# A change to a kernel

A Trainium2 kernel in Tile. Each change is traced through the code before it is run; then its result is given, and at the end why.

## The inputs

From the reference program:

~~~python
kernel_name = 'mk_sandwich_d2_jaxref_r8_b8f403'
~~~

The reference program's inputs, by name, type and shape:

~~~text
L0_attn_x: float32 [4, 1024, 128]
L0_attn_W_in: float32 [512, 128]
L0_attn_conv_w: float32 [256, 1, 3]
L0_attn_conv_b: float32 [256]
L0_attn_W_xproj: float32 [40, 256]
L0_attn_W_dt: float32 [256, 8]
L0_attn_b_dt: float32 [256]
L0_attn_A_log: float32 [256, 16]
L0_attn_D: float32 [256]
L0_attn_W_out: float32 [128, 256]
L0_ffn_gate_w: float32 [8, 128]
L0_ffn_W1: float32 [8, 128, 512]
L0_ffn_b1: float32 [8, 512]
L0_ffn_W2: float32 [8, 512, 128]
L0_ffn_b2: float32 [8, 128]
L0_ffn_sW1: float32 [128, 512]
L0_ffn_sb1: float32 [512]
L0_ffn_sW2: float32 [512, 128]
L0_ffn_sb2: float32 [128]
L1_attn_Wq: float32 [128, 512]
L1_attn_Wkv: float32 [128, 1024]
L1_attn_Wout: float32 [512, 128]
L1_attn_lambda_q1: float32 [32]
L1_attn_lambda_k1: float32 [32]
L1_attn_lambda_q2: float32 [32]
L1_attn_lambda_k2: float32 [32]
L1_attn_gamma: float32 [64]
L1_ffn_ln1_w: float32 [128]
L1_ffn_ln1_b: float32 [128]
L1_ffn_ln2_w: float32 [128]
L1_ffn_ln2_b: float32 [128]
L1_ffn_smha_sim: float32 [128, 8]
L1_ffn_smha_gates: float32 [8]
L1_ffn_q_proj: float32 [8, 128, 128]
L1_ffn_k_proj: float32 [8, 128, 128]
L1_ffn_v_proj: float32 [8, 128, 128]
L1_ffn_o_proj: float32 [8, 128, 128]
L1_ffn_moe_sim: float32 [128, 8]
L1_ffn_moe_gates: float32 [8]
L1_ffn_w1: float32 [8, 128, 128]
L1_ffn_w2: float32 [8, 128, 128]
~~~

## The kernel

This version passes the check below. Parts that the changes do not touch are left out, as marked.

~~~python
import math
from contextlib import ExitStack
import concourse.bass as bass
import concourse.tile as tile
from concourse import mybir
from concourse._compat import with_exitstack
from concourse.masks import make_causal_mask, make_identity
F32 = mybir.dt.float32
AF = mybir.ActivationFunctionType
ALU = mybir.AluOpType
AX = mybir.AxisListType
PSUM = bass.MemoryType.PSUM
DRAM = bass.MemoryType.DRAM
P = 128
B, T, C = 4, 1024, 128
NB = T // P
HALF = 512
# ... lines 18 to 20 left out
E, FF = 8, 512
NK = FF // P
H, HD = 8, 32
LAMBDA_INIT = 0.8 - 0.6 * math.exp(-0.3 * 1)
RMS_EPS = 1e-8
LAG = 3
QG = 2
V_CW, V_CB, V_BDT, V_D, V_A = 0, 3, 4, 5, 6
NV = V_A + NS
def bc(ap, shape):
    return ap.unsqueeze(len(shape) - 1).to_broadcast(shape)
@with_exitstack
def model_kernel(ctx: ExitStack, tc: tile.TileContext, a: dict, out: bass.AP):
    nc = tc.nc
    const = ctx.enter_context(tc.tile_pool(name="const", bufs=1))
    small = ctx.enter_context(tc.tile_pool(name="small", bufs=3))
    x_d = a["x"].rearrange("b (n p) c -> b p n c", p=P)
    out_d = out.rearrange("b (n p) c -> b p n c", p=P)
    xs = [const.tile([P, NB, C], F32, name=f"x{b}") for b in range(B)]
# ... lines 40 to 61 left out
    ident = const.tile([P, P], F32, name="ident")
    make_identity(nc, ident)
    eps = const.tile([P, 1], F32, name="eps")
    nc.vector.memset(eps, LN_EPS)
    before = const.tile([P, E, E], F32, name="before")
# ... lines 67 to 69 left out
    def ln_stats(src, n):
        st = small.tile([P, NB, 6], F32, name="ln_st")
        mv = small.tile([P, NB, 2], F32, name="ln_mv")
# ... lines 73 to 77 left out
        rs = small.tile([P, NB], F32, name="ln_rs")
        nc.vector.reciprocal(rs[:, 0:n], sd[:, 0:n])
        return mv, rs
    def layernorm(dst, src, n):
        mv, rs = ln_stats(src, n)
        for i in range(n):
            nc.vector.tensor_scalar(
                dst[:, i, :], src[:, i, :], mv[:, i, 0:1], rs[:, i : i + 1], ALU.subtract, ALU.mult
            )
    def add_layernorm(dst, src, n, pool):
        y = pool.tile([P, n, C], F32, name="ln_y")
        layernorm(y, src, n)
        nc.vector.tensor_tensor(dst, dst, y, ALU.add)
    def transpose_blocks(dst, src, n, pool, tag):
        for g in range(0, n, 4):
            ps = pool.tile([P, HALF], F32, name="tr_ps", tag=tag)
            m = min(4, n - g)
            for i in range(m):
                nc.tensor.transpose(ps[:, i * P : (i + 1) * P], src[:, g + i, :], ident)
            nc.scalar.copy(dst[:, g * P : (g + m) * P], ps[:, 0 : m * P])
# ... lines 98 to 122 left out
    f1 = tc.alloc_tile_pool(name="f1", bufs=1, side="right")
    f2 = tc.alloc_tile_pool(name="f2", bufs=2, side="right")
    with ExitStack() as ph:
        ps = ph.enter_context(tc.tile_pool(name="l0_ps", bufs=2, space=PSUM))
        ps_y = ph.enter_context(tc.tile_pool(name="m_psy", bufs=1, space=PSUM))
        ps_h = ph.enter_context(tc.tile_pool(name="f_psh", bufs=2, space=PSUM))
        ps_e = ph.enter_context(tc.tile_pool(name="f_pse", bufs=1, space=PSUM))
        ps_s = ph.enter_context(tc.tile_pool(name="m_pss", bufs=1, space=PSUM))
# ... lines 131 to 136 left out
        def mamba(p1, p2, p3):
            xnTs = {}
            def front(b, h):
                if h == 0:
                    xn = p1.tile([P, NB, C], F32, name="m_xn")
# ... lines 142 to 145 left out
                    transpose_blocks(xnTs[b][:, 1 : T + 1], xn, NB, ps, "l0")
                xnT, t0 = xnTs[b], h * HALF
                uc = p2.tile([P, 2, HALF], F32, name="m_uc")
                zs = p2.tile([P, 2, HALF], F32, name="m_zs")
                for j in range(2):
                    pp = ps.tile([P, HALF], F32, name="m_pp", tag="l0")
                    for k in range(3):
                        nc.tensor.matmul(
                            pp, w_u[:, k, j * P : (j + 1) * P], xnT[:, t0 + k : t0 + k + HALF], start=k == 0, stop=k == 2
                        )
                    pin(nc.scalar.activation(uc[:, j, :], pp, AF.Silu, bias=vec[:, j, V_CB : V_CB + 1]))
                for j in range(2):
                    pp = ps.tile([P, HALF], F32, name="m_pp", tag="l0")
                    nc.tensor.matmul(
                        pp, w_in[:, DE + j * P : DE + (j + 1) * P], xnT[:, t0 + 1 : t0 + 1 + HALF], start=True, stop=True
                    )
                    pin(nc.scalar.activation(zs[:, j, :], pp, AF.Silu))
                proj = p2.tile([NPROJ, HALF], F32, name="m_proj")
                pp = ps.tile([P, HALF], F32, name="m_pp", tag="l0")
                for j in range(2):
                    nc.tensor.matmul(pp[0:NPROJ, :], w_x[:, j, :], uc[:, j, :], start=j == 0, stop=j == 1)
                nc.scalar.copy(proj, pp[0:NPROJ, :])
                bc_d = dr.tile([NPROJ, HALF], F32, name="m_bcd")
                nc.sync.dma_start(bc_d, proj)
                delta = p2.tile([P, 2, HALF], F32, name="m_delta")
                du = p2.tile([P, 2, HALF], F32, name="m_du")
# ... lines 172 to 174 left out
                for j in range(2):
                    bdt = vec[:, j, V_BDT : V_BDT + 1]
                    pp = ps.tile([P, HALF], F32, name="m_pp", tag="l0")
                    nc.tensor.matmul(pp, w_dt[:, j * P : (j + 1) * P], proj[0:DTR, :], start=True, stop=True)
                    nc.scalar.activation(ex[:, j, :], pp, AF.Abs, bias=bdt)
                    nc.vector.tensor_scalar(delta[:, j, :], pp, bdt, 0.0, ALU.add, ALU.max)
                pin(nc.scalar.activation(ex, ex, AF.Exp, scale=-1.0))
                pin(nc.scalar.activation(lg, ex, AF.Ln, bias=1.0))
                nc.gpsimd.tensor_scalar(ro, ex, 1.0, -1.0, ALU.add, ALU.add)
                nc.gpsimd.tensor_tensor(ex, ex, ro, ALU.subtract)
                nc.vector.tensor_tensor(delta, delta, lg, ALU.add)
                nc.vector.tensor_tensor(delta, delta, ex, ALU.add)
                nc.vector.tensor_tensor(du, delta, uc, ALU.mult)
                return uc, zs, bc_d, delta, du
            ready = front(0, 0)
            yield 30
            for g in range(2 * B):
                b, h = g // 2, g % 2
                uc, zs, bc_d, delta, du = ready
                if h == 0:
                    state = p2.tile([P, 2, NS], F32, name="m_state")
                y_ps = [ps_y.tile([P, HALF], F32, name=f"m_y{j}") for j in range(2)]
                for n in range(NS):
# ... lines 198 to 201 left out
                    for j in range(2):
                        da = p3.tile([P, HALF], F32, name="m_da", bufs=6)
                        pin(nc.scalar.activation(da, delta[:, j, :], AF.Exp, scale=neg_a[:, j, n : n + 1]))
                        hb = p3.tile([P, HALF], F32, name="m_hb", bufs=6)
                        nc.gpsimd.tensor_tensor(hb, du[:, j, :], bt, ALU.mult)
                        hh = ps_s.tile([P, HALF], F32, name="m_hh")
                        nc.vector.tensor_tensor_scan(
                            hh, da, hb, 0.0 if h == 0 else state[:, j, n : n + 1], ALU.mult, ALU.add
                        )
                        if h == 0:
                            nc.vector.tensor_copy(state[:, j, n : n + 1], hh[:, HALF - 1 : HALF])
                        nc.vector.tensor_tensor(hb, hh, ct, ALU.mult)
                        nc.tensor.matmul(y_ps[j], ident, hb, start=n == 0, stop=n == NS - 1)
                    yield 5.2
                    if n == NS - 7 and g + 1 < 2 * B:
                        ready = front((g + 1) // 2, (g + 1) % 2)
                        yield 8
                y = uc
                for j in range(2):
                    nc.vector.scalar_tensor_tensor(
                        y[:, j, :], uc[:, j, :], vec[:, j, V_D : V_D + 1], y_ps[j], ALU.mult, ALU.add
                    )
                nc.vector.tensor_tensor(y, y, zs, ALU.mult)
                po = ps.tile([P, 4, C], F32, name="m_po", tag="l0")
# ... lines 226 to 232 stand in the diff
            xn = f2.tile([P, 4, C], F32, name="f_xn")
            layernorm(xn, xh, 4)
            xnT = f2.tile([P, HALF], F32, name="f_xnT")
            transpose_blocks(xnT, xn, 4, ps, "l0")
            lg = ps.tile([P, 4, E], F32, name="f_lg", tag="l0")
            for i in range(4):
                nc.tensor.matmul(lg[:, i, :], xnT[:, i * P : (i + 1) * P], gate_w, start=True, stop=True)
            mx = f1.tile([P, 4], F32, name="f_mx")
            nc.vector.tensor_reduce(mx, lg, AX.X, ALU.max)
            pr = f1.tile([P, 4, E], F32, name="f_pr")
            nc.vector.tensor_tensor(pr, lg, bc(mx, [P, 4, E]), ALU.subtract)
            pin(nc.scalar.activation(pr, pr, AF.Exp))
            s2 = f1.tile([P, 4, E], F32, name="f_s2")
            top2(s2, pr, 4, f1)
            nc.vector.tensor_tensor(pr, pr, s2, ALU.mult)
            comb = f1.tile([P, 4, E + 1], F32, name="f_comb")
            nc.vector.memset(comb[:, :, E : E + 1], 1.0)
            normalized(comb[:, :, 0:E], pr, 4, f1)
            combT = f2.tile([E + 1, HALF], F32, name="f_combT")
            tp = ps.tile([P, HALF], F32, name="f_ct", tag="l0")
            for i in range(4):
                nc.tensor.transpose(tp[0 : E + 1, i * P : (i + 1) * P], comb[:, i, :], ident)
            nc.scalar.copy(combT, tp[0 : E + 1, :])
            cb_d = dr.tile([E, HALF], F32, name="f_cbd")
            nc.sync.dma_start(cb_d, combT[0:E, :])
            yield 10
            def up(e):
                ht = f2.tile([P, NK, HALF], F32, name="f_ht")
                for k in range(NK):
                    hp = ps_h.tile([P, HALF], F32, name="f_hp")
                    nc.tensor.matmul(hp, w1[:, e, k * P : (k + 1) * P], xnT, start=True, stop=True)
                    i = e * NK + k
                    pin(nc.scalar.activation(ht[:, k, :], hp, AF.Gelu, bias=b1[:, i : i + 1]))
# ... lines 266 to 268 left out
            ht = up(E)
            for i, e in enumerate(order):
                nxt = up(order[i + 1]) if e < E - 1 or e == E else None
                yp = ps_e.tile([P, HALF], F32, name="f_yp")
                if e == E:
                    nc.tensor.matmul(yp, b2, combT, start=True, stop=False)
                for k in range(NK):
                    nc.tensor.matmul(yp, w2[:, e, k, :], ht[:, k, :], start=k == 0 and e < E, stop=k == NK - 1)
                if e == E:
                    nc.scalar.copy(acc, yp)
                else:
                    cb = f2.tile([P, HALF], F32, name="f_cb")
                    nc.sync.dma_start(cb, cb_d[e, :].partition_broadcast(P))
                    nc.vector.tensor_tensor(cb, yp, cb, ALU.mult)
                    nc.gpsimd.tensor_tensor(acc, acc, cb, ALU.add)
                ht = nxt
                yield 10
# ... lines 286 to 292 stand in the diff
                if running is None and ready:
                    running = experts(*ready.pop(0))
                    at_f = max(at_f, at_m)
                if running is not None and at_f <= at_m:
                    took = next(running, None)
                    if took is None:
                        running = None
                    else:
                        at_f += took
                    continue
                took = next(m, "end")
                if took == "end":
                    break
                if took is None:
                    ready.append(halves.pop(0))
                else:
                    at_m += took
            return running, ready
        halves = [(b, h) for b in range(B) for h in range(2)]
# ... lines 312 to 316 left out
        wb = ctx.enter_context(tc.tile_pool(name="wb", bufs=1, reuse_waits="tile"))
        w_q = load(wb, "w_q", [P, 2 * H * HD], a["w_q"], nc.sync)
        w_kv = load(wb, "w_kv", [P, 4 * H * HD], a["w_kv"], nc.sync)
        w_out = load(wb, "w_out", [P, 4, C], a["w_out"].rearrange("(k p) c -> p k c", p=P), nc.sync)
        lams = load(wb, "lams", [P, 4, HD], a["lams"].partition_broadcast(P).rearrange("p (k d) -> p k d", k=4), nc.sync)
        gam = load(wb, "gam", [P, 1], a["gam"].unsqueeze(1), nc.sync)
        lnw = load(wb, "lnw", [P, 4, C], a["lnw"].partition_broadcast(P).rearrange("p (k d) -> p k d", k=4), nc.sync)
        sims = load(wb, "sims", [P, 2 * E], a["sims"], nc.sync)
        gates = load(wb, "gates", [P, 2 * E], a["gates"].partition_broadcast(P), nc.sync)
        ew = {}
        for nm in ("q_proj", "k_proj", "v_proj", "o_proj", "e_w1", "e_w2"):
            ew[nm] = load(wb, nm, [P, E, P], a[nm].rearrange("e c h -> c e h"), nc.sync)
        for _ in running or ():
            pass
        for bh in ready:
            for _ in experts(*bh):
                pass
    f2.release()
    f1.release()
    wa.release()
    with ExitStack() as ph:
        p1 = ph.enter_context(tc.tile_pool(name="d1", bufs=1))
        p2 = ph.enter_context(tc.tile_pool(name="d2", bufs=2))
# ... lines 340 to 345 stand in the diff
        nc.vector.tensor_reduce(le, lm, AX.X, ALU.add)
        nc.scalar.activation(le, le, AF.Exp)
        nlam = p1.tile([P, 1], F32, name="d_nlam")
        nc.vector.tensor_tensor(nlam, le[:, 1:2], le[:, 0:1], ALU.subtract)
# ... lines 350 to 386 stand in the diff
                                g = slice((2 * s + c) * HD, (2 * s + c + 1) * HD)
                                if nm == "q":
# ... lines 389 to 517 stand in the diff
        ps = ph.enter_context(tc.tile_pool(name="r_ps", bufs=3, space=PSUM))
        ps_y = ph.enter_context(tc.tile_pool(name="r_psy", bufs=1, space=PSUM))
        ps_2 = ph.enter_context(tc.tile_pool(name="r_ps2", bufs=2, space=PSUM))
        causal = p1.tile([P, P], F32, name="causal")
        make_causal_mask(nc, causal, mask_val=-3.0e38)
        ones = p1.tile([P, P], F32, name="ones")
        nc.vector.memset(ones, 1.0)
        sq = p1.tile([P, 2 * E], F32, name="r_sq")
        nc.vector.tensor_tensor(sq, sims, sims, ALU.mult)
        cs = ps.tile([P, 2 * E], F32, name="r_cs", tag="rps")
        nc.tensor.matmul(cs, ones, sq, start=True, stop=True)
        nc.scalar.activation(sq, cs, AF.Sqrt)
        nc.vector.tensor_scalar_max(sq, sq, 1e-12)
        rq = p1.tile([P, 2 * E], F32, name="r_rq")
        nc.vector.reciprocal(rq, sq)
        simn = p1.tile([P, 2 * E], F32, name="r_simn")
        nc.vector.tensor_tensor(simn, sims, rq, ALU.mult)
        nc.scalar.activation(gates, gates, AF.Sigmoid)
        sel4 = p1.tile([P, E, P], F32, name="sel4")
        for g in range(4):
            rows = slice(g * 32, (g + 1) * 32)
            nc.vector.tensor_copy(sel4[rows, :, :], bc(ident[rows, g * 32 : g * 32 + E], [32, E, P]))
        def spread_rows(w, nm, bufs):
            wT = p1.tile([P, T], F32, name=nm, bufs=bufs)
            for g in range(2):
                tp = ps.tile([P, HALF], F32, name="r_tw", tag="rps")
                for i in range(4):
                    nc.tensor.transpose(tp[:, i * P : (i + 1) * P], w[:, g * 4 + i, :, :].rearrange("p a c -> p (a c)"), ident)
                nc.scalar.copy(wT[:, g * HALF : (g + 1) * HALF], tp)
            return wT
        def spread(wT, e, h):
            out = ps_2.tile([P, 2, HALF], F32, name="r_bp", tag="rps2")
            for j in range(2):
                g = (e % 4 + j) * 32
                nc.tensor.matmul(
                    out[:, j, :],
                    sel4[g : g + 32, e + j, :],
                    wT[g : g + 32, h * HALF : (h + 1) * HALF],
                    start=True,
                    stop=True,
                )
            return out
        def weighted(src, wT, h, nm):
            ts = [p1.tile([P, 4, HALF], F32, name=nm, bufs=2) for _ in range(2)]
            for e in range(0, E, 2):
                bp = spread(wT, e, h)
                nc.vector.tensor_tensor(
                    ts[e // 4][:, e % 4 : e % 4 + 2, :], bp, src.unsqueeze(1).to_broadcast([P, 2, HALF]), ALU.mult
                )
            return ts
        def affine(t, k):
            for o, op in ((0, ALU.mult), (1, ALU.add)):
                w = lnw[:, k + o, :].unsqueeze(1).to_broadcast([P, NB, C])
                nc.vector.tensor_tensor(t, t, w, op)
        def gating(rw, nT, n, k):
            sq = p2.tile([P, NB, C], F32, name="g_sq", tag="r_pt")
            nc.scalar.activation(sq, n, AF.Square)
            nn = p1.tile([P, NB], F32, name="g_nn")
            nc.vector.tensor_reduce(nn, sq, AX.X, ALU.add)
            nc.scalar.activation(nn, nn, AF.Sqrt)
            nc.vector.tensor_scalar_max(nn, nn, 1e-12)
            rn = p1.tile([P, NB], F32, name="g_rn")
            nc.vector.reciprocal(rn, nn)
            lp = ps.tile([P, NB, E], F32, name="g_lp", tag="rps")
# ... lines 582 to 584 left out
            nc.vector.tensor_tensor(l, lp, bc(rn, [P, NB, E]), ALU.mult)
            nc.vector.tensor_tensor(l, l, gates[:, k * E : (k + 1) * E].unsqueeze(1).to_broadcast([P, NB, E]), ALU.subtract)
# ... lines 587 to 589 left out
            nc.vector.tensor_reduce(no, on, AX.X, ALU.max)
# ... lines 591 to 593 left out
            nc.vector.tensor_tensor(t2, t2, bc(no, [P, NB, E]), ALU.mult)
            nc.vector.tensor_tensor(on, on, t2, ALU.max)
            nc.vector.tensor_scalar_max(l, l, 0.0)
            nc.scalar.activation(l, l, AF.Exp)
# ... lines 598 to 604 left out
        def batch(b):
# ... lines 606 to 617 left out
            wT = spread_rows(rw, "r_wT", 2)
            yield 11
            qkv = {nm: p1.tile([P, T], F32, name=f"r_{nm}", bufs=1 if nm == "v_proj" else 2) for nm in ("q_proj", "k_proj", "v_proj")}
            for h in range(2):
                cols = slice(h * HALF, (h + 1) * HALF)
                ns = weighted(nT[:, cols], wT, h, "r_ns")
                yield 3
                for nm in ("q_proj", "k_proj", "v_proj"):
                    pp = ps.tile([P, HALF], F32, name="r_pp", tag="rps")
                    for e in range(E):
                        nc.tensor.matmul(pp, ew[nm][:, e, :], ns[e // 4][:, e % 4, :], start=e == 0, stop=e == E - 1)
                    nc.scalar.copy(qkv[nm][:, cols], pp)
                    yield 7
            q, k = qkv["q_proj"], qkv["k_proj"]
            v = p1.tile([P, NB * P], F32, name="r_v", bufs=2)
            transpose_blocks(v, qkv["v_proj"].rearrange("p (n c) -> p n c", c=P), NB, ps, "rps")
            yield 2
            hs = xin
            se = p1.tile([P, NB], F32, name="r_se")
            ri = p1.tile([P, NB], F32, name="r_ri")
            for h in range(2):
                pT = p1.tile([P, NB, 4, P], F32, name="r_pT")
                for qb in range(h * 4, h * 4 + 4):
                    nk = (qb + 1) * P
                    sp = ps_2.tile([P, T], F32, name="r_sp", tag="rps2")
                    for c in range(0, nk, HALF):
                        cols = slice(c, min(c + HALF, nk))
                        nc.tensor.matmul(sp[:, cols], q[:, qb * P : nk], k[:, cols], start=True, stop=True)
                    nc.vector.tensor_tensor(sp[:, qb * P : nk], sp[:, qb * P : nk], causal, ALU.add)
                    m = small.tile([P, 1], F32, name="r_m")
                    nc.vector.tensor_reduce(m, sp[:, 0:nk], AX.X, ALU.max)
                    nc.vector.tensor_scalar_mul(m, m, -SC)
                    pt = p2.tile([P, T], F32, name="r_pt")
                    nc.scalar.activation(pt[:, 0:nk], sp[:, 0:nk], AF.Exp, bias=m, scale=SC, accum_out=se[:, qb : qb + 1])
                    tp = ps_2.tile([P, NB, P], F32, name="r_tp", tag="rps2")
                    for kb in range(qb + 1):
                        nc.tensor.transpose(tp[:, kb, :], pt[:, kb * P : (kb + 1) * P], ident)
                    nc.scalar.copy(pT[:, 0 : qb + 1, qb - h * 4, :], tp[:, 0 : qb + 1, :])
                    yield 3 + qb * 0.5
                op = ps.tile([P, 4, P], F32, name="r_op", tag="rps")
                for kb in range(h * 4 + 4):
                    lo = max(0, kb - h * 4)
                    nc.tensor.matmul(
                        op[:, lo:, :], v[:, kb * P : (kb + 1) * P], pT[:, kb, lo:, :], start=kb == 0, stop=kb == h * 4 + 3
                    )
                oT = p1.tile([P, HALF], F32, name="r_oT", tag="r_half")
                nc.scalar.copy(oT, op.rearrange("p a c -> p (a c)"))
                nc.vector.reciprocal(ri[:, h * 4 : h * 4 + 4], se[:, h * 4 : h * 4 + 4])
                yield 5
                as_ = weighted(oT, wT, h, "r_as")
                yield 3
                for i in range(4):
                    po = ps.tile([P, C], F32, name="r_po", tag="rps")
                    for e in range(E):
                        nc.tensor.matmul(po, as_[e // 4][:, e % 4, i * P : (i + 1) * P], ew["o_proj"][:, e, :], start=e == 0, stop=e == E - 1)
                    n = h * 4 + i
                    nc.vector.scalar_tensor_tensor(hs[:, n, :], po, ri[:, n : n + 1], xin[:, n, :], ALU.mult, ALU.add)
                    yield 2.5
            n2 = p1.tile([P, NB, C], F32, name="r_n", bufs=2)
            layernorm(n2, hs, NB)
            affine(n2, 2)
            yield 6
            nT = p1.tile([P, T], F32, name="r_nT", bufs=2)
            transpose_blocks(nT, n2, NB, ps, "rps")
            yield 3
            gating(rw, nT, n2, 1)
            wT = spread_rows(rw, "r_wT2", 1)
            yield 11
            for h in range(2):
                cols = slice(h * HALF, (h + 1) * HALF)
                yp = ps_y.tile([P, HALF], F32, name="r_yp")
                def up(e):
                    it = p2.tile([P, 2, HALF], F32, name="r_it")
                    for j in range(2):
                        ip = ps.tile([P, HALF], F32, name="r_ip", tag="rps")
                        nc.tensor.matmul(ip, ew["e_w1"][:, e + j, :], nT[:, cols], start=True, stop=True)
                        nc.scalar.activation(it[:, j, :], ip, AF.Gelu)
                    nc.vector.tensor_tensor(it, it, spread(wT, e, h), ALU.mult)
                    return it
                it = up(0)
                for e in range(0, E, 2):
                    nxt = up(e + 2) if e < E - 2 else None
                    for j in range(2):
                        nc.tensor.matmul(yp, ew["e_w2"][:, e + j, :], it[:, j, :], start=e + j == 0, stop=e + j == E - 1)
                    it = nxt
                    yield 4
                yT = p1.tile([P, 4, P], F32, name="r_yT", tag="r_half")
                nc.vector.tensor_copy(yT.rearrange("p a c -> p (a c)"), yp)
                tp = ps.tile([P, 4, C], F32, name="r_tp2", tag="rps")
                for i in range(4):
# ... lines 708 to 714 stand in the diff
        waiting = list(range(B))
        streams = [[0.0, batch(waiting.pop(0))], [float(LEAD), batch(waiting.pop(0))]]
        while streams:
            st = min(streams, key=lambda x: x[0])
            took = next(st[1], None)
            if took is not None:
                st[0] += took
            elif waiting:
                st[1] = batch(waiting.pop(0))
            else:
                streams.remove(st)
def kernel(**inputs):
    import numpy as np
    import concourse.bacc as bacc
    from concourse.bass_utils import run_bass_kernel_spmd as run
    def L0(n):
# ... lines 731 to 735 left out
    arrays = {
        "x": L0("attn_x"),
        "w_in": L0("attn_W_in").T,
# ... lines 739 to 748 left out
        "conv": L0("attn_conv_w")[:, 0, :].T.reshape(-1),
        "w_x": np.concatenate([w_x[nb:], w_x[:nb]], axis=0).T,
        "w_dt": L0("attn_W_dt").T,
        "w_o": L0("attn_W_out").T,
        "gate_w": L0("ffn_gate_w").T,
        "w1": L0("ffn_W1"),
        "sw1": L0("ffn_sW1"),
        "b1": np.concatenate([L0("ffn_b1"), L0("ffn_sb1")[None]], axis=0).reshape(-1, P).T,
# ... lines 757 to 760 left out
        "w_kv": L1("attn_Wkv"),
        "w_out": L1("attn_Wout"),
# ... lines 763 to 780 left out
    res = nc.dram_tensor("out_dram", (B, T, C), F32, kind="ExternalOutput").ap()
# ... lines 782 to 785 left out
~~~

## The check

Each version is built for the chip and then run in the instruction-level simulator with its race detector on. The run must end, and the outputs must be finite and agree with the reference within bounds. A version can fail by a data race, a semaphore race, a deadlock, NaN or inf, wrong values, a read of memory that it has not written, or a refusal by the build. The simulator fills memory that was never written with NaN and refuses most reads of bytes that still belong to an earlier tile. Tile gives a tile its slot at its first write; tiles of one tag take their slots in the order in which the code first writes them, while other ready work may be reordered; a deadlock over slots is found when the kernel is built.

## Change 1, to the kernel above

~~~diff
--- before.py
+++ after.py
@@ -226,7 +226,7 @@
                 for i in range(4):
                     for j in range(2):
                         nc.tensor.matmul(po[:, i, :], y[:, j, i * P : (i + 1) * P], w_o[:, j, :], start=j == 0, stop=j == 1)
-                add_layernorm(xs[b][:, h * 4 : h * 4 + 4, :], po, 4, small)
+                add_layernorm(xs[b][:, h * 4 : h * 4 + 4, :], po, 4, p1)
                 yield None
         def experts(b, h):
             xh = xs[b][:, h * 4 : h * 4 + 4, :]
@@ -286,7 +286,7 @@
             tp = ps.tile([P, 4, C], F32, name="f_tp", tag="l0")
             for i in range(4):
                 nc.tensor.transpose(tp[:, i, :], acc[:, i * P : (i + 1) * P], ident)
-            add_layernorm(xh, tp, 4, small)
+            add_layernorm(xh, tp, 4, f1)
         def side_by_side(m):
             ready, running, at_m, at_f = [], None, 0.0, 0.0
             while True:
@@ -340,6 +340,16 @@
         dr = ph.enter_context(tc.tile_pool(name="d_dram", bufs=2, space=DRAM))
         ps_s = ph.enter_context(tc.tile_pool(name="d_pss", bufs=3, space=PSUM))
         ps_v = ph.enter_context(tc.tile_pool(name="d_psv", bufs=2, space=PSUM))
+        mvs = p1.tile([P, B * NB, 2], F32, name="d_mvs")
+        for b in range(B):
+            st = p2.tile([P, NB, 6], F32, name="d_st")
+            for i in range(NB):
+                nc.vector.bn_stats(st[:, i, :], xs[b][:, i, :])
+                nc.vector.bn_aggr(mvs[:, b * NB + i, :], st[:, i, :])
+        rss = p1.tile([P, B * NB], F32, name="d_rss")
+        for part in (slice(0, (B - 1) * NB), slice((B - 1) * NB, B * NB)):
+            nc.scalar.activation(rss[:, part], mvs[:, part, 1], AF.Sqrt, bias=eps)
+            nc.vector.reciprocal(rss[:, part], rss[:, part])
         lm = p1.tile([P, 2, HD], F32, name="d_lm")
         nc.vector.tensor_tensor(lm, lams[:, 0:4:2, :], lams[:, 1:4:2, :], ALU.mult)
         le = p1.tile([P, 2], F32, name="d_le")
@@ -350,37 +360,47 @@
         nc.vector.tensor_scalar_add(nlam, nlam, -LAMBDA_INIT)
         for k in range(4):
             nc.vector.tensor_scalar(w_out[:, k, :], w_out[:, k, :], gam, 1.0 - LAMBDA_INIT, ALU.mult, ALU.mult)
-        for b in range(B):
-            xn = p1.tile([P, NB, C], F32, name="d_xn")
-            layernorm(xn, xs[b], NB)
-            xnT = p1.tile([P, T], F32, name="d_xnT")
-            transpose_blocks(xnT, xn, NB, ps_v, "dpv")
-            v = p1.tile([P, NB, 2 * H * HD], F32, name="d_v")
-            for i in range(NB):
-                pp = ps_v.tile([P, HALF], F32, name="d_pp", tag="dpv")
-                nc.tensor.matmul(pp, xnT[:, i * P : (i + 1) * P], w_kv[:, 2 * H * HD :], start=True, stop=True)
-                nc.scalar.copy(v[:, i, :], pp)
-            oT = p1.tile([P, 4, T], F32, name="d_oT")
-            ses = p1.tile([P, NB, H, 2], F32, name="d_ses", bufs=2)
-            qk = {}
-            def queries_keys(hp):
+        sum2 = p1.tile([P, 16, 2], F32, name="d_sum2")
+        nc.vector.memset(sum2, 0.0)
+        for a in range(2):
+            nc.vector.memset(sum2[a * 64 : (a + 1) * 64, :, a : a + 1], 1.0)
+        sel2 = p1.tile([P, 2, 64], F32, name="d_sel2")
+        for g in range(4):
+            rows = slice(g * 32, (g + 1) * 32)
+            nc.vector.tensor_copy(sel2[rows, :, :], bc(ident[rows, g * 32 : g * 32 + 2], [32, 2, 64]))
+        class Batch:
+            def __init__(self, b):
+                self.b, self.qk, self.v, self.oT = b, {}, {}, {}
+                self.ses = p2.tile([P, NB, H, 2], F32, name="d_ses")
+            def front(self):
+                xn = p1.tile([P, NB, C], F32, name="d_w")
+                for i in range(NB):
+                    n = self.b * NB + i
+                    nc.vector.tensor_scalar(
+                        xn[:, i, :], xs[self.b][:, i, :], mvs[:, n, 0:1], rss[:, n : n + 1], ALU.subtract, ALU.mult
+                    )
+                self.xnT = p1.tile([P, T], F32, name="d_xnT")
+                for g in range(2):
+                    def turn(ps, g=g):
+                        for i in range(4):
+                            nc.tensor.transpose(ps[:, i * P : (i + 1) * P], xn[:, g * 4 + i, :], ident)
+                    yield turn, lambda ps, g=g: nc.scalar.copy(self.xnT[:, g * HALF : (g + 1) * HALF], ps)
+            def heads(self, hp):
                 for a in range(2):
                     q = p2.tile([P, T], F32, name="d_q", bufs=4)
                     k = p2.tile([P, HALF], F32, name="d_k", bufs=4)
-                    qk[2 * hp + a] = q, k
+                    self.qk[2 * hp + a] = q, k
                 for w, sc, nm in ((w_q, HD**-0.5, "q"), (w_kv, 1.0, "k")):
-                    st = p2.tile([P, T], F32, name=f"d_{nm}s", bufs=1)
+                    st = p1.tile([P, T], F32, name="d_qks")
                     for c in range(2):
                         cols = slice(c * HALF, (c + 1) * HALF)
-                        pp = ps_v.tile([P, HALF], F32, name="d_pp", tag="dpv")
-                        nc.tensor.matmul(pp, w[:, hp * P : (hp + 1) * P], xnT[:, cols], start=True, stop=True)
-                        nc.vector.tensor_scalar_mul(st[:, cols], pp, sc)
-                        if c == 0:
-                            yield
+                        def project(ps):
+                            nc.tensor.matmul(ps, w[:, hp * P : (hp + 1) * P], self.xnT[:, cols], start=True, stop=True)
+                        yield project, lambda ps: nc.scalar.activation(st[:, cols], ps, AF.Copy, scale=sc)
                     fl = dr.tile([P, T], F32, name=f"d_{nm}f")
                     nc.sync.dma_start(fl, st)
                     for a in range(2):
-                        q, k = qk[2 * hp + a]
+                        q, k = self.qk[2 * hp + a]
                         for s in range(2):
                             src = slice((2 * a + s) * HD, (2 * a + s + 1) * HD)
                             for c in range(2):
@@ -389,129 +409,241 @@
                                     nc.sync.dma_start(q[g, :], fl[src, :])
                                 else:
                                     nc.sync.dma_start(k[g, :], fl[src, c * HALF : (c + 1) * HALF])
-                    yield
-            class Unit:
-                def __init__(self, h, qb, wT):
-                    self.h, self.qb, self.wT = h, qb, wT
-                    self.sp, self.pe = [], []
-                    self.se = ses[:, qb, h, :]
-                def products(self):
-                    q, k = qk[self.h]
-                    for s in range(2):
-                        sp = ps_s.tile([P, T], F32, name="d_sp")
-                        for c in range(2):
-                            g = slice((2 * s + c) * HD, (2 * s + c + 1) * HD)
+                v = self.v[hp] = p2.tile([P, NB, P], F32, name="d_v")
+                for g in range(2):
+                    def project(ps):
+                        for i in range(4):
+                            t0 = (g * 4 + i) * P
                             nc.tensor.matmul(
-                                sp[:, c * HALF : (c + 1) * HALF],
-                                q[g, self.qb * P : (self.qb + 1) * P],
-                                k[g, :],
+                                ps[:, i * P : (i + 1) * P],
+                                self.xnT[:, t0 : t0 + P],
+                                w_kv[:, 2 * H * HD + hp * P : 2 * H * HD + (hp + 1) * P],
                                 start=True,
                                 stop=True,
                             )
-                        self.sp.append(sp)
-                def exponents(self, s):
-                    m = small.tile([P, 1], F32, name="d_m", bufs=6)
-                    nc.vector.tensor_reduce(m, self.sp[s], AX.X, ALU.max, negate=True)
-                    pt = p2.tile([P, T], F32, name=f"d_pt{s}", tag=f"d_pt{s}", bufs=LAG + 2 - s)
-                    nc.scalar.activation(pt, self.sp[s], AF.Exp, bias=m, accum_out=self.se[:, s : s + 1])
-                    self.pe.append(pt)
-                def factor(self):
-                    self.cf = small.tile([P, 1], F32, name="d_cf", bufs=6)
-                    nc.vector.reciprocal(self.cf, self.se[:, 1:2])
-                    nc.vector.tensor_scalar(self.cf, self.cf, self.se[:, 0:1], nlam, ALU.mult, ALU.mult)
-                def combined(self):
-                    p, p_2 = self.pe
-                    if self.h % 2 == 0:
-                        nc.gpsimd.tensor_scalar_mul(p_2, p_2, self.cf)
-                        nc.gpsimd.tensor_tensor(p, p, p_2, ALU.add)
-                    else:
-                        nc.vector.scalar_tensor_tensor(p, p_2, self.cf, p, ALU.mult, ALU.add)
-                def turned(self, c):
-                    a, qi = self.h % 2, self.qb % QG
-                    tp = ps_v.tile([P, 4, P], F32, name="d_tp", tag="dpv")
-                    for i in range(4):
-                        kb = c * 4 + i
-                        nc.tensor.transpose(tp[:, i, :], self.pe[0][:, kb * P : (kb + 1) * P], ident)
-                    nc.scalar.copy(self.wT[c][:, :, a, qi * P : (qi + 1) * P], tp)
-                def values(self, c):
-                    hp, g = self.h // 2, self.qb // QG
-                    op = ps_v.tile([P, QG * P], F32, name="d_op", tag="dpv")
-                    for i in range(4):
-                        for a in range(2):
-                            h = 2 * hp + a
+                    yield project, lambda ps: nc.scalar.copy(v[:, g * 4 : g * 4 + 4, :].rearrange("p n c -> p (n c)"), ps)
+            def tail(self):
+                sp = p1.tile([P, NB * 4, 16, 2], F32, name="d_sp1")
+                s1 = self.ses[:, :, :, 0].rearrange("p n (j a) -> p (n j) a", a=2)
+                nc.vector.tensor_copy(sp, s1.unsqueeze(2).to_broadcast([P, NB * 4, 16, 2]))
+                sT = p1.tile([P, T], F32, name="d_sT")
+                rn = p1.tile([P, T], F32, name="d_rn")
+                def squares(sq, h, js):
+                    for j in js:
+                        nc.scalar.activation(sq[:, j, :], self.oT[j][:, h * HALF : (h + 1) * HALF], AF.Square)
+                sq = p1.tile([P, 4, HALF], F32, name="d_w")
+                for h in range(2):
+                    cols = slice(h * HALF, (h + 1) * HALF)
+                    def turn(ps):
+                        for i in range(4):
+                            blk = sp[:, (h * 4 + i) * 4 : (h * 4 + i + 1) * 4, :, :]
+                            nc.tensor.transpose(ps[:, i * P : (i + 1) * P], blk.rearrange("p j r a -> p (j r a)"), ident)
+                    yield turn, lambda ps: nc.scalar.activation(sT[:, cols], ps, AF.Copy, scale=RMS_EPS)
+                    squares(sq, 0, (2 * h, 2 * h + 1))
+                for h in range(2):
+                    cols = slice(h * HALF, (h + 1) * HALF)
+                    def sums(ps):
+                        for j in range(4):
                             nc.tensor.matmul(
-                                op[a * 64 : (a + 1) * 64, :],
-                                v[:, c * 4 + i, h * 64 : (h + 1) * 64],
-                                self.wT[c][:, i, a, :],
-                                start=i == 0,
-                                stop=i == 3,
+                                ps[j * 32 : (j + 1) * 32, :],
+                                sum2.rearrange("p r a -> p (r a)"),
+                                sq[:, j, :],
+                                start=True,
+                                stop=True,
                             )
-                    dst = oT[:, hp, g * QG * P : (g + 1) * QG * P]
-                    if c == 0:
-                        nc.vector.tensor_copy(dst, op)
-                    else:
-                        nc.vector.tensor_tensor(dst, dst, op, ALU.add)
-            for _ in queries_keys(0):
-                pass
-            with tc.manual_schedule():
-                units, last = [], H * NB - 1
-                prep = iter(())
-                for n in range(H * NB + LAG + QG + 1):
-                    if n <= last:
-                        hp, g, qi, a = n // (2 * NB), n // (2 * QG), n // 2 % QG, n % 2
-                        if n % (2 * NB) == 0 and hp < H // 2 - 1:
-                            prep = queries_keys(hp + 1)
-                        if n % (2 * QG) == 0:
-                            wT = [p2.tile([P, 4, 2, QG * P], F32, name=f"d_wT{c}") for c in range(2)]
-                        u = Unit(2 * hp + a, g * QG % NB + qi, wT)
-                        units.append(u)
+                    yield sums, lambda ps: nc.scalar.copy(rn[:, cols], ps)
+                    if h == 0:
+                        sq = p1.tile([P, 4, HALF], F32, name="d_w")
+                        squares(sq, 1, (0, 1))
+                        yield None
+                        squares(sq, 1, (2, 3))
+                nc.scalar.activation(rn, rn, AF.Sqrt, scale=1.0 / (2 * HD))
+                nc.gpsimd.tensor_tensor(rn, rn, sT, ALU.add)
+                yield None
+                nc.vector.reciprocal(rn, rn)
+                for h in range(2):
+                    cols = slice(h * HALF, (h + 1) * HALF)
+                    for j in range(4):
+                        rows = slice(j * 32, (j + 1) * 32)
+                        def spread(ps):
+                            nc.tensor.matmul(
+                                ps, sel2[rows, :, :].rearrange("k a c -> k (a c)"), rn[rows, cols], start=True, stop=True
+                            )
+                        yield spread, lambda ps: nc.vector.tensor_tensor(
+                            self.oT[j][:, cols], self.oT[j][:, cols], ps, ALU.mult
+                        )
+                pr = p1.tile([P, NB, C], F32, name="d_w")
+                mv = p1.tile([P, NB, 2], F32, name="d_mv")
+                st = p2.tile([P, NB, 6], F32, name="d_st")
+                for i in range(NB):
+                    def project(ps):
+                        for j in range(4):
+                            nc.tensor.matmul(
+                                ps[:, 0:C], self.oT[j][:, i * P : (i + 1) * P], w_out[:, j, :], start=j == 0, stop=j == 3
+                            )
+                    yield project, lambda ps: nc.scalar.copy(pr[:, i, :], ps[:, 0:C])
+                    nc.vector.bn_stats(st[:, i, :], pr[:, i, :])
+                    nc.vector.bn_aggr(mv[:, i, :], st[:, i, :])
+                rs = p1.tile([P, NB], F32, name="d_rs")
+                nc.scalar.activation(rs, mv[:, :, 1], AF.Sqrt, bias=eps)
+                yield None
+                nc.vector.reciprocal(rs, rs)
+                for g in range(2):
+                    for i in range(g * 4, g * 4 + 4):
+                        nc.vector.tensor_scalar(
+                            pr[:, i, :], pr[:, i, :], mv[:, i, 0:1], rs[:, i : i + 1], ALU.subtract, ALU.mult
+                        )
+                    yield None
+                nc.vector.tensor_tensor(xs[self.b], xs[self.b], pr, ALU.add)
+        class Unit:
+            def __init__(self, batch, h, qb, wT):
+                self.batch, self.h, self.qb, self.wT = batch, h, qb, wT
+                self.pe = [None, None]
+                self.se = batch.ses[:, qb, h, :]
+            def products(self):
+                q, k = self.batch.qk[self.h]
+                self.sp = [ps_s.tile([P, T], F32, name="d_sp") for _ in range(2)]
+                for s in (1, 0):
+                    for c in range(2):
+                        g = slice((2 * s + c) * HD, (2 * s + c + 1) * HD)
+                        nc.tensor.matmul(
+                            self.sp[s][:, c * HALF : (c + 1) * HALF],
+                            q[g, self.qb * P : (self.qb + 1) * P],
+                            k[g, :],
+                            start=True,
+                            stop=True,
+                        )
+            def maximum(self, s):
+                self.m = small.tile([P, 1], F32, name="d_m", bufs=6)
+                nc.vector.tensor_reduce(self.m, self.sp[s], AX.X, ALU.max, negate=True)
+            def exponents(self, s):
+                pt = self.pe[s] = p2.tile([P, T], F32, name=f"d_pt{s}", tag=f"d_pt{s}", bufs=LAG + 2 - 2 * s)
+                nc.scalar.activation(pt, self.sp[s], AF.Exp, bias=self.m, accum_out=self.se[:, s : s + 1])
+            def factor(self):
+                self.cf = small.tile([P, 1], F32, name="d_cf", bufs=6)
+                nc.vector.reciprocal(self.cf, self.se[:, 1:2])
+                nc.vector.tensor_scalar(self.cf, self.cf, self.se[:, 0:1], nlam, ALU.mult, ALU.mult)
+            def combined(self):
+                p, p_2 = self.pe
+                if self.h % 2 == 0:
+                    nc.gpsimd.tensor_tensor(p_2, p_2, self.cf.to_broadcast([P, T]), ALU.mult)
+                    nc.gpsimd.tensor_tensor(p, p, p_2, ALU.add)
+                else:
+                    nc.vector.scalar_tensor_tensor(p, p_2, self.cf, p, ALU.mult, ALU.add)
+            def turned(self, c):
+                a, qi = self.h % 2, self.qb % QG
+                tp = ps_v.tile([P, 4, P], F32, name="d_tp", tag="dpv")
+                for i in range(4):
+                    kb = c * 4 + i
+                    nc.tensor.transpose(tp[:, i, :], self.pe[0][:, kb * P : (kb + 1) * P], ident)
+                nc.scalar.copy(self.wT[c][:, :, a, qi * P : (qi + 1) * P], tp)
+            def values(self, c):
+                hp, g = self.h // 2, self.qb // QG
+                op = ps_v.tile([P, QG * P], F32, name="d_op", tag="dpv")
+                for i in range(4):
+                    for a in range(2):
+                        nc.tensor.matmul(
+                            op[a * 64 : (a + 1) * 64, :],
+                            self.batch.v[hp][:, c * 4 + i, a * 64 : (a + 1) * 64],
+                            self.wT[c][:, i, a, :],
+                            start=i == 0,
+                            stop=i == 3,
+                        )
+                if hp not in self.batch.oT:
+                    self.batch.oT[hp] = p2.tile([P, T], F32, name="d_oT", bufs=7)
+                dst = self.batch.oT[hp][:, g * QG * P : (g + 1) * QG * P]
+                if c == 0:
+                    nc.vector.tensor_copy(dst, op)
+                else:
+                    nc.vector.tensor_tensor(dst, dst, op, ALU.add)
+        def begin(*steps):
+            for st in steps:
+                both = next(st, "end")
+                if both != "end":
+                    break
+            if both in (None, "end"):
+                return lambda: None
+            ps = ps_v.tile([P, HALF], F32, name="d_x", tag="dpv")
+            both[0](ps)
+            return lambda: both[1](ps)
+        def chain(*gens):
+            for g in gens:
+                yield from g
+        BU = H * NB
+        PU = 2 * NB
+        batches = [Batch(0)]
+        for both in chain(batches[0].front(), batches[0].heads(0)):
+            ps = ps_v.tile([P, HALF], F32, name="d_x", tag="dpv")
+            both[0](ps)
+            both[1](ps)
+        with tc.manual_schedule():
+            units, last = [], B * BU - 1
+            prep = tail = iter(())
+            for n in range(last + LAG + QG + 2):
+                bi, r = n // BU, n % BU
+                u, old = None, units[n - 1] if 0 <= n - 1 <= last else None
+                if n <= last:
+                    hp, g, qi, a = r // PU, r // (2 * QG), r // 2 % QG, r % 2
+                    batch = batches[bi]
+                    if r % PU == 0:
+                        if hp < H // 2 - 1:
+                            prep = batch.heads(hp + 1)
+                        elif bi < B - 1:
+                            batches.append(Batch(bi + 1))
+                            prep = chain(tail, batches[-1].front(), batches[-1].heads(0))
+                    if n % (2 * QG) == 0:
+                        wT = [p2.tile([P, 4, 2, QG * P], F32, name=f"d_wT{c}") for c in range(2)]
+                    u = Unit(batch, 2 * hp + a, g * QG % NB + qi, wT)
+                    units.append(u)
+                if bi > 0 and r == LAG + QG + 3:
+                    tail = batches[bi - 1].tail()
+                took = lambda: None
+                if n % 2 == 0:
+                    if u:
                         u.products()
+                        took = begin(prep, tail)
+                    took()
+                    if u:
+                        u.maximum(0)
+                    if old:
+                        old.factor()
+                    if 0 <= n - LAG <= last:
+                        units[n - LAG].turned(0)
+                    if u:
                         u.exponents(0)
-                    if 0 <= n - 1 <= last:
-                        units[n - 1].factor()
-                    if n <= last:
-                        next(prep, None)
+                        u.maximum(1)
+                    if 0 <= n - LAG <= last:
+                        units[n - LAG].turned(1)
+                    if u:
+                        u.exponents(1)
+                    if old:
+                        old.combined()
+                else:
+                    took = begin(tail)
+                    if u:
+                        u.products()
+                    took()
+                    if u:
+                        u.maximum(0)
+                        u.exponents(0)
+                    if old:
+                        old.factor()
+                        old.combined()
                     for c in range(2):
                         m = n - LAG - 1 - c * QG
                         if 0 <= m <= last and m % (2 * QG) == 2 * QG - 1:
                             units[m].values(c)
                     if 0 <= n - LAG <= last:
+                        units[n - LAG].turned(1)
                         units[n - LAG].turned(0)
-                        units[n - LAG].turned(1)
-                    if 0 <= n - 1 <= last:
-                        units[n - 1].combined()
-                    if n <= last:
+                    if u:
+                        u.maximum(1)
                         u.exponents(1)
-            r1 = p1.tile([P, NB, H], F32, name="d_r1")
-            nc.vector.reciprocal(r1, ses[:, :, :, 0])
-            at = v.rearrange("p n (h d) -> p n h d", h=H)
-            ss = p1.tile([P, NB, H], F32, name="d_ss")
-            for i in range(NB):
-                tp = ps_v.tile([P, H, 2 * HD], F32, name="d_tp2", tag="dpv")
-                for j in range(4):
-                    nc.tensor.transpose(tp[:, 2 * j : 2 * j + 2, :].rearrange("p a c -> p (a c)"), oT[:, j, i * P : (i + 1) * P], ident)
-                nc.vector.tensor_tensor(at[:, i, :, :], tp, bc(r1[:, i, :], [P, H, 2 * HD]), ALU.mult)
-                sq = p2.tile([P, H, 2 * HD], F32, name="d_sq", tag="d_pt1", bufs=LAG + 1)
-                nc.scalar.activation(sq, at[:, i, :, :], AF.Square)
-                nc.vector.tensor_reduce(ss[:, i, :], sq, AX.X, ALU.add)
-            nc.scalar.activation(ss, ss, AF.Sqrt, scale=1.0 / (2 * HD))
-            nc.vector.tensor_scalar_add(ss, ss, RMS_EPS)
-            rn = p1.tile([P, NB, H], F32, name="d_rn")
-            nc.vector.reciprocal(rn, ss)
-            aT = oT
-            for i in range(NB):
-                nc.vector.tensor_tensor(at[:, i, :, :], at[:, i, :, :], bc(rn[:, i, :], [P, H, 2 * HD]), ALU.mult)
-                tp = ps_v.tile([P, 4, P], F32, name="d_tp3", tag="dpv")
-                for j in range(4):
-                    nc.tensor.transpose(tp[:, j, :], at[:, i, 2 * j : 2 * j + 2, :].rearrange("p a c -> p (a c)"), ident)
-                nc.scalar.copy(aT[:, :, i * P : (i + 1) * P], tp)
-            for g in range(2):
-                po = ps_v.tile([P, 4, C], F32, name="d_po", tag="dpv")
-                for i in range(4):
-                    t0 = (g * 4 + i) * P
-                    for j in range(4):
-                        nc.tensor.matmul(po[:, i, :], aT[:, j, t0 : t0 + P], w_out[:, j, :], start=j == 0, stop=j == 3)
-                add_layernorm(xs[b][:, g * 4 : g * 4 + 4, :], po, 4, small)
+        for both in batches[-1].tail():
+            if both:
+                ps = ps_v.tile([P, HALF], F32, name="d_x", tag="dpv")
+                both[0](ps)
+                both[1](ps)
     with ExitStack() as ph:
         p1 = ph.enter_context(tc.tile_pool(name="r1", bufs=1))
         p2 = ph.enter_context(tc.tile_pool(name="r2", bufs=2))
@@ -708,7 +840,7 @@
                     nc.tensor.transpose(tp[:, i, :], yT[:, i, :], ident)
                 blk = slice(h * 4, h * 4 + 4)
                 nc.vector.tensor_tensor(hs[:, blk, :], hs[:, blk, :], tp, ALU.add)
-                add_layernorm(xs[b][:, blk, :], hs[:, blk, :], 4, small)
+                add_layernorm(xs[b][:, blk, :], hs[:, blk, :], 4, p1)
                 nc.sync.dma_start(out_d[b, :, blk, :], xs[b][:, blk, :])
                 yield 4
         LEAD = 60
~~~

### Trace

1. Hunks in order.
   - Mamba `add_layernorm`: `ln_y` moves from `small` (3 slots) to `p1`.
   - Experts: `ln_y` moves to `f1`.
   - Attention setup: new `d_mvs`, `d_st`, `d_rss` hold the statistics of all batches.
   - The per-batch loop becomes `Batch` (generators `front`, `heads`, `tail`), `Unit`, `begin` and one 256-unit schedule. Tags: `d_w`, `d_xnT`, `d_qks`, `d_v`(2), `d_oT`(7), `d_ses`(2), `d_pt0`(5), `d_pt1`(3), `d_wT0/1`(2), `dpv`(2), `d_sp`(3).
   - Last phase: `ln_y` moves to `p1`.

2. `ln_y`. It is written by `layernorm(y, src, n)` and read by the next add; every caller passes n=4. With one slot, the next first write follows that add in code order. Closed.

3. Statistics. `mvs` and `rss` are filled for 32 blocks from `xs[b]` before any tail adds into `xs`. `front` of batch b reads rows b*8+i, and `xs[b]` changes only in tail b, after front b. The two `part` slices cover 0..23 and 24..31. All of it is written before it is read.

4. PSUM banks. `d_sp` is 4 KiB, two banks, times 3, so 6; `dpv` takes 2; total 8. Can `products` block forever? Unit n writes sp[1] then sp[0]; both tiles of unit n-1 were read by `exponents(0)` and `exponents(1)`, emitted one trip earlier, so three slots suffice. For `dpv`, at most one `d_x` is outstanding: on odd trips `begin(tail)` opens it, `products` uses `d_sp` only, and `took()` drains it before `values` or `turned`. No cycle arises.

5. Late binding. Do the closures in `heads` see a later `cols`, `st`, `g` or `v`? `begin` calls `both[0](ps)` at once, and the returned lambda runs in the same trip before any `next`. The prologue and epilogue call both halves immediately. In `front`, g is bound by default. The names stay current.

6. Prep timing. `heads` yields 2+2+2=6 items, on r=0,2,..,10 of each 16. In the last head pair, chain gives front 2 + heads 6 = 8 items on r=48,50,..,62, exactly 8 even trips, so q, k and v of the next batch's pair 0 are all emitted before n=64. The k DMAs go out on the resume that yields the seventh item, r=60.

7. Tail timing. Yields: turn 2, sums 2 plus one None, None, spread 8, project 8, None, two Nones: 25, then the end call, 26. It starts at r=8; even r=8,10 still belong to prep. Calls: odd 9,11,13,15 and even 12,14 make 6; pairs 1 and 2 give 8+2 each. The 26th call is at r=47, so the final add into `xs` precedes the chain at r=48. Had it run late, `chain(tail, ...)` would still finish it before `front`.

8. Slots across batches.
   - `d_oT`: the old batch holds 4; new ones start at r=7, 23 and 39, making 7; the fourth at r=55 follows the last project read.
   - The last old `values(1)` is at n=63+4+2=69, r=5, before the tail.
   - `d_v`: last read of pair hp is offset 5 in the next pair; pair hp+2 is first written at offset 8, or at offset 12 where it is the next batch's pair 0.
   - `d_w`: xn is read by r=50; the first sq is read by sums h=0 before the second is written; pr follows sums h=1.
   - `d_xnT` is last read by r=42 and rewritten at 48.
   - `d_wT`: group g is read until 4g+9; its slot is rewritten at 4g+11.
   - `d_pt0` needs 4 of 5; `d_pt1` needs 2 of 3.
   - `d_ses`: two batches live, and the older one's copy is long past.

   Nothing is allocated ahead of its release.

9. Values. `sp` repeats s1 so a transpose gives row j*32+2r+a = s1 of head 2j+a. `sum2` has ones at partitions a*64..+63 in column 2r+a, so the sums land in the same rows. rn = 1/(rms(o)+eps*s1), equal to the old division by s1 followed by the RMS. `sel2` rows 0 and 1 of each 32 send rn to halves a=0 and a=1, matching oT rows a*64. `v[hp]` columns a*64 match the old h*64. `w_out[:, j, :]` meets rows of pair j as before. The arithmetic agrees.

10. Operands. The sums matmuls write 32 partitions at 0,32,64,96 of one bank with `start=True`; the Trainium skill's PSUM page states that the cleared region is per bank and 32-partition quadrant, so the four do not disturb each other. `spread` has lhsT and rhs both starting at j*32 with K=32, start partitions that page group for TensorE also lists. GpSimd gets `rn`, `sT`, `p`, `p_2` and a broadcast `cf`, all SBUF; the PSUM reads sit on ScalarE and VectorE. Each VectorE instruction reads at most one PSUM tensor.

11. Tail end. n reaches 261; values(1) of unit 255 falls at 255+4+2=261. r reaches 5 with bi=4, so no tail starts from there, and `batches[bi]` is read only for n<=255. The epilogue runs tail 3, skipping None. Rebinding `a` is harmless, since the printed loads came earlier.

12. SBUF bytes per partition.
   - Large d tiles: p1 8192+5*4096=28672; p2 16384+8192+8192+32768+20480+12288+28672=126976; together 155648.
   - Small d tiles, padded to 32: 1440+1408, giving 158496.
   - xs 16384: 174880. wb 35488: 210368. Const printed 800: 211168. small about 1440: 212608.
   - The Trainium skill's SBUF page gives about 208 KiB, 212992. A few hundred bytes remain.

   Moving `ln_y` out of `small` saved the 6144 that makes this fit. The left-out lines could add constants; the printed tiles fit.

13. Forecast. No ordering, slot or value fault was found. The riskiest new access is the `d_w` and `d_oT` reuse between a tail and the next batch, closed by the 26-call count ending at r=47 and by `chain(tail, ...)`. The remaining doubt is the narrow SBUF margin with some lines unseen. A pass is expected.

Verdict before the run: it passes the check (chance of passing: 77 in 100).

### Result

The version passed the check. It also gave the right result on a Trainium2 chip.

## Why change 1 passed

A near version deadlocked:

~~~text
DeadlockException: Deadlock detected!
Tile d_oT_10298 (needed by I-10299, InstTensorCopy from kernel.py::556) is waiting for a slot of tag 'd_oT' (without tag= or offset=, a tile's tag is its name) of pool 'd2' (bufs=6); all of that tag's slots are held by d_oT_6393, d_oT_7021, d_oT_7649, d_oT_8283, d_oT_8928, d_oT_9609.
Tile d_tp_10346 (needed by I-10347, InstMatmult from kernel.py::538) is waiting for a slot of tag 'dpv' of pool 'd_psv' (bufs=2); all of that tag's slots are held by d_op_10289, d_x_10335.
If the tiles on a line above must be live at the same time, raise bufs= for their tag or give some of them another tag.
  line 914, in kernel: with tile.TileContext(nc) as tc:
~~~

From that version to this one:

~~~diff
--- before.py
+++ after.py
@@ -551,5 +551,5 @@
                         )
                 if hp not in self.batch.oT:
-                    self.batch.oT[hp] = p2.tile([P, T], F32, name="d_oT", bufs=6)
+                    self.batch.oT[hp] = p2.tile([P, T], F32, name="d_oT", bufs=7)
                 dst = self.batch.oT[hp][:, g * QG * P : (g + 1) * QG * P]
                 if c == 0:
@@ -591,5 +591,5 @@
                         elif bi < B - 1:
                             batches.append(Batch(bi + 1))
-                            prep = chain(batches[-1].front(), batches[-1].heads(0))
+                            prep = chain(tail, batches[-1].front(), batches[-1].heads(0))
                     if n % (2 * QG) == 0:
                         wT = [p2.tile([P, 4, 2, QG * P], F32, name=f"d_wT{c}") for c in range(2)]
~~~

The place most easily broken is `d_oT`. Batch b's four tiles stay live until its `tail` has emitted the last `project`, while the next batch claims new ones at r=7, 23, 39 and 55.

`tail` is set at r=8. `heads` uses six even trips of each 16, so `tail` gets 6, 10 and 10 calls in the first three head pairs. The eight projects are calls 15 to 22. Call 20 falls at r=39 and call 22 at r=43, and every project reads all four old tiles. At r=39 the old four plus three new ones must therefore be live together. The fourth new tile, at r=55, comes after the last project. Seven slots are needed and enough: `name="d_oT", bufs=7`.

The near version had `bufs=6`. Its message lists six holders, with `d_oT_10298` waiting for a slot; it is needed by an `InstTensorCopy`, the `nc.vector.tensor_copy(dst, op)` of `values(0)`. By the count this is the seventh allocation. The blocked copy keeps `d_op_10289`, and with `d_x_10335` it fills `dpv`, so `d_tp_10346` cannot start. Likely the remaining projects, which would free the old tiles, sit behind that.

The rule is from the code and the message: tiles live at once must not exceed `bufs`.

The trace in hindsight. The forecast was right. Step 8 decided it with "r=7, 23 and 39, making 7" and the r=55 claim after the last project; step 7's 26 calls supply the timing, which recounts to a last project at r=43. 

The result settles the SBUF doubt of step 12, whose printed tiles recount to 212608 bytes of about 208 KiB. That step rested partly on left-out lines and on "about 1440" for `small`. Step 13 leans on the call count ending at r=47; for `d_oT` the tighter fact is r=43 against r=39 and r=55. The separate chip run settles that the result is right there too; the simulator pass alone would not.

To carry over. When a batch's tail is interleaved with the next batch's work in a fixed order, as here under `tc.manual_schedule()`, count for each tag the trips of its new first writes against the trip of the old tiles' last read; the largest number live at once must not exceed `bufs`.
